# A change to a kernel

A Trainium2 kernel in raw Bass. Each change is traced through the code before it is run; then its result is given, and at the end why.

## The inputs

From the reference program:

~~~python
kernel_name = 'mk_adj_preln_d2_adj_r2_321b0d'
_drawn_inputs = setup_inputs
def setup_inputs(seed: int=0):
    np.random.seed(seed)
    _w = jnp.asarray
    def _rec_inputs():
        import jax
        import jax.numpy as jnp
        _gk = jax.random.key(seed)
        x = -0.0002928 + 1 * jax.random.normal(jax.random.fold_in(_gk, 1), (8, 1024, 128), jnp.float32)
        _a = jax.random.bernoulli(jax.random.fold_in(_gk, 2), 0.015625, (8, 1024, 1024))
        adj = _a.astype(jnp.int32)
        return (x, adj)
    x, adj = _rec_inputs()
    def _L0_gnn_setup():
        import jax, jax.numpy as jnp
        import numpy as np
        IN_F = 128
        OUT_F = 128
        ALPHA = 0.2
        def _xavier(key, shape, gain=1.414):
            fan_in, fan_out = (shape[0], shape[1])
            limit = gain * np.sqrt(6.0 / (fan_in + fan_out))
            return jax.random.uniform(key, shape, jnp.float32, -limit, limit)
        key = jax.random.key(seed)
        k1, k2, k3, k4 = jax.random.split(key, 4)
        B, N = (8, 1024)
        h = jax.random.normal(k1, (B, N, IN_F), jnp.float32)
        adj = jax.random.randint(k2, (B, N, N), 0, 2, jnp.int32)
        W = _xavier(k3, (IN_F, OUT_F))
        a = _xavier(k4, (2 * OUT_F, 1))
        return {'h': h, 'adj': adj, 'W': W, 'a': a}
    _L0_gnn_all = _L0_gnn_setup()
    _L0_gnn_in = {k: v for k, v in _L0_gnn_all.items() if k in ('W', 'a')}
    del _L0_gnn_all
    def _L1_gnn_setup():
        import jax, jax.numpy as jnp
        import numpy as np
        NEG_INF = -1000000000.0
        LEAKY_SLOPE = 0.2
        key = jax.random.key(seed)
        k1, k2, k3, k4 = jax.random.split(key, 4)
        B, N, D_in, D_out = (8, 1024, 128, 128)
        x = jax.random.normal(k1, (B, N, D_in), dtype=jnp.float32)
        adj_matrix = jax.random.randint(k2, (B, N, N), 0, 2, dtype=jnp.int32)
        W = jax.random.normal(k3, (D_out, D_in), dtype=jnp.float32) / np.sqrt(D_in)
        a = jax.random.normal(k4, (1, 2 * D_out), dtype=jnp.float32) / np.sqrt(2 * D_out)
        return {'x': x, 'adj_matrix': adj_matrix, 'W': W, 'a': a}
    _L1_gnn_all = _L1_gnn_setup()
    _L1_gnn_in = {k: v for k, v in _L1_gnn_all.items() if k in ('W', 'a')}
    del _L1_gnn_all
    return {'x': x, 'adj': adj, 'L0_gnn_W': _L0_gnn_in['W'], 'L0_gnn_a': _L0_gnn_in['a'], 'L1_gnn_W': _L1_gnn_in['W'], 'L1_gnn_a': _L1_gnn_in['a']}
def setup_inputs(seed=0):
    import zlib
    import numpy as np
    out = dict(_drawn_inputs(seed))
    spreads = {}
    factors = {}
    for name, (base, spread) in spreads.items():
        noise = np.random.default_rng([zlib.crc32(name.encode()), seed]).standard_normal(out[name].shape)
        drawn = base * np.exp(spread * noise) if base else spread * noise
        out[name] = jnp.asarray(drawn.astype(out[name].dtype))
    for name, factor in factors.items():
        out[name] = (out[name] * factor).astype(out[name].dtype)
    return out
~~~

## The kernel

This version passes the check below. Parts that the changes do not touch are left out, as marked.

~~~python
from contextlib import ExitStack
import concourse.bass as bass
from concourse import mybir
P = 128
F32 = mybir.dt.float32
I32 = mybir.dt.int32
ALU = mybir.AluOpType
ACT = mybir.ActivationFunctionType
AX_X = mybir.AxisListType.X
SLOPE = 0.2
EPS = 1e-5
EMPTY = 2.0 ** -112
Q_SCALE = 2.0 ** 80
def gat_two_layers(nc, x, adj, w0, w0t, a0, w1, w1t, a1, r_rows, out):
    B, T, _, N = adj.shape
    D = x.shape[2]
    C = D + 1
    E = D + 2
    BANK = 512
    NB = 3
    HALF = T // 2
    ADJ_SLOTS = 3
    LAST = 2 * B - 1
    LAST_SPLIT = T // 2
    WARM = (20, 2, 2, 3)
    EARLY_STATS = 6
    bank_of = [(i // NB, i % NB) for i in range(T)]
    tiles_in = [NB, NB, T - 2 * NB]
    stages = [(l, b) for l in range(2) for b in range(B)]
    stage_of = {lb: n for n, lb in enumerate(stages)}
    SPREAD = (1,)
# ... lines 32 to 34 left out
    with ExitStack() as ctx:
        def sb(name, shape, dt=F32):
            return ctx.enter_context(nc.sbuf_tensor(name, shape, dt))
        def ps(name, shape):
            return ctx.enter_context(nc.psum_tensor(name, shape, F32))
        def sem(name):
            return ctx.enter_context(nc.semaphore(name))
        ident = sb("ident", [P, P])
        neg_half = sb("neg_half", [P, T])
        gate = sb("gate", [P, 1])
        rT = sb("rT", [T, P])
        act_gate = sb("act_gate", [P, 1])
        w_ext = sb("w_ext", [P, 2, E])
        w_tr = sb("w_tr", [P, 2, D])
# ... lines 49 to 51 left out
        stats = sb("stats", [P, T, 6])
        mean2 = sb("mean2", [P, T])
        mdiff = sb("mdiff", [P, T])
        m2sum = sb("m2sum", [P, T])
        negmean = sb("negmean", [P, T])
        shift = sb("shift", [P, T])
        between = sb("between", [P, T])
        vareps = sb("vareps", [P, T])
# ... lines 60 to 70 left out
        args = sb("args", [P, 3, T])
        sqr = sb("sqr", [P, 2, 3, T])
        row_r = sb("row_r", [P, 2, N])
        uniform = sb("uniform", [P, 2, C])
        pbuf = sb("pbuf", [P, T, N])
        accs = sb("accs", [P, T, C])
        rec = sb("rec", [P, T])
# ... lines 78 to 81 left out
        tp = ps("tp", [P, 2 * BANK])
        HSUM0 = acc[:, NB - 1, 0:1]
        WA = (prj[:, 0, 0:2], acc[:, 1, 0:2])
        USUM = prj[:, NB - 1, tiles_in[-1] * E:tiles_in[-1] * E + D]
# ... lines 86 to 88 left out
        adj_in = [[sem(f"adj_in{s}_{t}") for t in range(T)] for s in range(ADJ_SLOTS)]
# ... lines 90 to 96 left out
        pool_halves = sem("pool_halves")
        pool_means = sem("pool_means")
# ... lines 99 to 103 left out
        hsum_ready = sem("hsum_ready")
        usum_done = sem("usum_done")
        q_rstd_ready = sem("q_rstd_ready")
        p_half = sem("p_half")
        sqr0_ready = sem("sqr0_ready")
        row0_ready = sem("row0_ready")
        r_spread = sem("r_spread")
# ... lines 111 to 113 left out
        bn_done = sem("bn_done")
        halves_done = sem("halves_done")
        mean_ready = sem("mean_ready")
        vareps_ready = sem("vareps_ready")
        rstd_ready = sem("rstd_ready")
        shift_ready = sem("shift_ready")
        xn_ready = sem("xn_ready")
        tr_done = sem("tr_done")
# ... lines 122 to 127 left out
        cmax_ready = sem("cmax_ready")
        z_ready = sem("z_ready")
        args_ready = sem("args_ready")
        sqr_ready = sem("sqr_ready")
        q_ready = sem("q_ready")
        r_turned = sem("r_turned")
        rT_ready = sem("rT_ready")
        r_written = sem("r_written")
        row_in = sem("row_in")
        p_ready = sem("p_ready")
# ... lines 138 to 151 left out
        def x3_at(b):
            return x_at(b).rearrange("p (t d) -> p t d", t=T)
        def adj_at(n, t):
            s = ((n % ADJ_SLOTS) * T + t) * N
            return adj_sb[:, s:s + N]
        def before_drain(n):
            return 4 if n == 1 else 2
        def spread_rows(m):
            return len([k for k in SPREAD if k < m])
        def loaded_rows(m):
            return len([k for k in range(1, m + 1) if k not in SPREAD])
        def xn_before(m):
            return T * m - HALF
        block = ctx.enter_context(nc.Block())
        @block.sync
        def _(sp):
            def load_x(b):
                sp.dma_start(x_at(b), xv[b]).then_inc(x_in[b], 16)
            def load_adj(n, t):
                if n >= ADJ_SLOTS:
                    sp.wait_ge(p_ready, T * (n - ADJ_SLOTS) + t + 1)
                sp.dma_start(adj_at(n, t), adj[stages[n][1], t]).then_inc(adj_in[n % ADJ_SLOTS][t], 16)
            def load_row(m):
                k = loaded_rows(m)
                sp.wait_ge(rT_ready, k)
                sp.dma_start(r_rows, rT[:, :]).then_inc(r_written, 16)
                sp.wait_ge(r_written, 16 * k)
                sp.dma_start(row_r[:, m % 2, :],
                             r_rows.rearrange("t p -> (t p)").partition_broadcast(P)
                             ).then_inc(row_in, 16)
            def store(b):
                sp.wait_ge(hp_free, stage_of[1, b] + 1)
                sp.dma_start(ov[b], x_at(b)).then_inc(out_stored[b], 16)
            sp.dma_start(x_sb[:, 0:HALF * D], xv[0][:, 0:HALF * D]).then_inc(x_half, 16)
            sp.dma_start(w_tr[:, 0, :], w0t).then_inc(w_in[0], 16)
            sp.dma_start(a_cols[:, 0, :], a0).then_inc(w_in[0], 16)
            sp.dma_start(w_ext[:, 0, 0:D], w0).then_inc(w_in[0], 16)
            load_x(1)
            for t in range(HALF):
                load_adj(0, t)
            load_x(2)
            for t in range(HALF, T):
                load_adj(0, t)
            for t in range(T):
                load_adj(1, t)
            load_x(3)
            for t in range(T):
                load_adj(2, t)
            for n in range(1, LAST):
                loads = n + 2 <= LAST
                if loads:
                    for t in range(3):
                        load_adj(n + 2, t)
                load_row(n + 1)
                if n + 3 < B:
                    load_x(n + 3)
                if loads:
                    for t in range(3, T):
                        load_adj(n + 2, t)
                if stages[n - 1][0] == 1:
                    store(stages[n - 1][1])
            store(B - 2)
            for k, (lo, hi) in enumerate(last_parts):
                sp.wait_ge(last_ready, k + 1)
                sp.dma_start(ov[B - 1][:, lo * D:hi * D],
                             x_at(B - 1)[:, lo * D:hi * D]).then_inc(out_stored[B - 1], 16)
            for b in range(B):
                sp.wait_ge(out_stored[b], 16 * (len(last_parts) if b == B - 1 else 1))
        @block.gpsimd
        def _(pool):
            def normaliser(m):
                pool.wait_ge(vareps_ready, m + 1)
                if m > 1:
                    pool.wait_ge(xn_ready, xn_before(m))
                nc.gpsimd.tensor_tensor(rstd[:, :], vareps[:, :], neg_half[:, :],
                                        ALU.pow).then_inc(rstd_ready, 1)
                pool.wait_ge(rstd_ready, m)
                nc.gpsimd.tensor_tensor(shift[:, :], negmean[:, :], rstd[:, :],
                                        ALU.mult).then_inc(shift_ready, 1)
            def variance(m):
                pool.wait_ge(bn_done, m + 1)
                nc.gpsimd.tensor_tensor(mdiff[:, :], stats[:, :, 1], stats[:, :, 4],
                                        ALU.subtract).then_inc(pool_halves, 1)
                nc.gpsimd.tensor_tensor(m2sum[:, :], stats[:, :, 2], stats[:, :, 5],
                                        ALU.add).then_inc(pool_halves, 1)
                pool.wait_ge(pool_halves, 3 * m + 2)
                nc.gpsimd.tensor_tensor(between[:, :], mdiff[:, :], mdiff[:, :],
                                        ALU.mult).then_inc(pool_means, 1)
                nc.gpsimd.tensor_scalar(m2sum[:, :], m2sum[:, :], D * EPS, 1.0 / D, ALU.add,
                                        ALU.mult).then_inc(pool_means, 1)
                pool.wait_ge(pool_means, 4 * m + 2)
                nc.gpsimd.tensor_scalar(between[:, :], between[:, :], 0.25, None,
                                        ALU.mult).then_inc(pool_means, 1)
                pool.wait_ge(pool_means, 4 * m + 3)
                nc.gpsimd.tensor_tensor(vareps[:, :], m2sum[:, :], between[:, :],
                                        ALU.add).then_inc(vareps_ready, 1)
            def centre(m):
                nc.gpsimd.tensor_tensor(mean2[:, :], stats[:, :, 1], stats[:, :, 4],
                                        ALU.add).then_inc(pool_halves, 1)
                pool.wait_ge(pool_halves, 3 * m)
                nc.gpsimd.tensor_scalar(negmean[:, :], mean2[:, :], -0.5, None,
                                        ALU.mult).then_inc(pool_means, 1)
            nc.gpsimd.memset(ident[:, :], 0.0).then_inc(const_set, 1)
            pool.wait_ge(const_set, 1)
            nc.gpsimd.affine_select(out=ident[:, :], in_=ident[:, :],
                                    compare_op=ALU.not_equal, fill=1.0, base=0,
                                    pattern=[[-1, P]], channel_multiplier=1).then_inc(const_set, 1)
            nc.gpsimd.memset(neg_half[:, :], -0.5).then_inc(const_set, 1)
            nc.gpsimd.memset(uniform[:, :, D:C], EMPTY * N).then_inc(const_set, 1)
            pool.wait_ge(const_set, 4)
            variance(0)
            pool.wait_ge(vareps_ready, 1)
            nc.gpsimd.tensor_tensor(rstd0[:, :], vareps[:, :], neg_half[:, :],
                                    ALU.pow).then_inc(rstd0_ready, 1)
            pool.wait_ge(rstd0_ready, 1)
            pool.wait_ge(xn_ready, HALF)
            pool.wait_ge(xn_dve, HALF)
            pool.wait_ge(bn_done, 2)
            centre(1)
            variance(1)
            for m in range(1, LAST + 1):
                normaliser(m)
        @block.scalar
        def _(act):
            def centre_first():
# ... lines 277 to 285 left out
            def copy_hsum_first():
                act.wait_ge(hsum_done, 1)
                nc.scalar.activation(hsum[:, :], HSUM0, ACT.Copy).then_inc(hsum_ready, 1)
            def copy_row_first():
                act.wait_ge(r_spread, 2)
                nc.scalar.activation(row_r[:, 0, N // 2:N], tp[:, N // 2:N],
                                     ACT.Copy).then_inc(row0_ready, 1)
                act.wait_ge(p_half, 1)
                nc.scalar.activation(row_r[:, 0, 0:N // 2], tp[:, 0:N // 2],
                                     ACT.Copy).then_inc(row0_ready, 1)
            def scale_wh_first(tiles):
                act.wait_ge(q_rstd_ready, 1)
                if tiles[-1] >= 2 * NB:
                    act.wait_ge(e_copied, 3)
                for t in tiles:
                    k, s = bank_of[t]
                    nc.scalar.activation(wh[:, 0, t, 0:D], prj[:, k, s * E:s * E + D], ACT.Copy,
                                         scale=q_rstd[:, t:t + 1]).then_inc(wh_ready, 1)
            def normalise(m):
                act.wait_ge(tr_done, m)
                act.wait_ge(shift_ready, m)
                nc.scalar.activation(act_gate[:, :], shift[:, 0:1], ACT.Copy)
                src = x3_at(stages[m][1])
                for t in range(T):
                    nc.scalar.activation(xn[:, t, :], src[:, t, :], ACT.Identity,
                                         bias=shift[:, t:t + 1],
                                         scale=rstd[:, t:t + 1]).then_inc(xn_ready, 1)
            def copy_hT(m):
                act.wait_ge(tr_done, m + 1)
                nc.scalar.activation(hT[:, :], tp[:, :], ACT.Relu,
                                     accum_out=hsum[:, :]).then_inc(hT_ready, 1)
            def exps(m):
                act.wait_ge(args_ready, m + 1)
                nc.scalar.activation(sqr[:, m % 2, :, :], args[:, :, :],
                                     ACT.Exp).then_inc(sqr_ready, 1)
                act.wait_ge(sqr_ready, m + 1)
                nc.scalar.mul(wh[:, m % 2, :, D], sqr[:, m % 2, 1, :], Q_SCALE).then_inc(q_ready, 1)
            def scale_wh(m, tiles=range(T)):
                act.wait_ge(q_ready, m + 1)
                for t in tiles:
                    k, s = bank_of[t]
                    nc.scalar.activation(wh[:, m % 2, t, 0:D], prj[:, k, s * E:s * E + D],
                                         ACT.Copy,
                                         scale=wh[:, m % 2, t, D:C]).then_inc(wh_ready, 1)
# ... lines 330 to 342 left out
                    cols = slice(h * (N // 2), (h + 1) * (N // 2))
                    nc.scalar.activation(row_r[:, m % 2, cols], tp[:, cols],
                                         ACT.Copy).then_inc(row_copied, 1)
            def copy_r(m):
                act.wait_ge(r_turned, loaded_rows(m))
                nc.scalar.activation(rT[:, :], tp[0:T, 0:P], ACT.Copy).then_inc(rT_ready, 1)
            def scale_accs(e):
                act.wait_ge(rec_ready, e + 1)
                for t in range(T):
                    op = nc.scalar.activation(hp[:, t, :], hp[:, t, :], ACT.Copy,
                                              scale=rec[:, t:t + 1])
                op.then_inc(hp_ready, 1)
            def elu_exp(e):
                l, b = stages[e]
                act.wait_ge(hp_ready, e + 1)
                if b > 0:
                    act.wait_ge(x1_ready, b)
                nc.scalar.activation(ex[:, :, :], hp, ACT.Exp).then_inc(ex_ready, 1)
                act.wait_ge(ex_ready, b + 1)
                nc.scalar.activation(ex[:, :, :], ex[:, :, :], ACT.Relu, bias=1.0,
                                     scale=-1.0).then_inc(elu_ready, 1)
# ... lines 364 to 376 left out
            exps_first()
            copy_hsum_first()
            scale_wh_first(range(1))
            copy_row_first()
            scale_wh_first(range(1, 3))
            normalise(1)
            scale_wh_first(range(3, T - 1))
            copy_hT(1)
            scale_wh_first(range(T - 1, T))
            normalise(2)
            exps(1)
            scale_wh(1, range(3))
            copy_row(1)
            scale_wh(1, range(3, T))
            copy_hT(2)
            for n in range(1, LAST + 1):
                elu = stages[n - 1][0] == 0
                if n == LAST:
                    seed_last()
                scale_accs(n - 1)
                if n < LAST:
                    exps(n + 1)
                    copy_r(n + 1)
                    elu_exp(n - 1) if elu else None
                    if n + 2 <= LAST:
                        normalise(n + 2)
                    scale_wh(n + 1)
                if n + 2 <= LAST:
                    copy_hT(n + 2)
        @block.vector
        def _(dve):
# ... lines 408 to 446 left out
            def statistics(m):
                l, b = stages[m]
                if l:
                    dve.wait_ge(x1_ready, b + 1)
                else:
                    dve.wait_ge(x_in[b], 16)
                dve.wait_ge(vareps_ready, m)
                nc.vector.memset(gate[:, :], 0.0)
                src = x3_at(b)
                for t in range(T):
                    st = nc.vector.bn_stats(stats[:, t, :], src[:, t, :])
                st.then_inc(bn_done, 1)
            def moments(m):
                dve.wait_ge(bn_done, m + 1)
                dve.wait_ge(shift_ready, m - 1)
                nc.vector.tensor_tensor(mdiff[:, :], stats[:, :, 1], stats[:, :, 4],
                                        ALU.subtract).then_inc(halves_done, 1)
                nc.vector.scalar_tensor_tensor(m2sum[:, :], stats[:, :, 2], D * EPS, stats[:, :, 5],
                                               ALU.add, ALU.add).then_inc(halves_done, 1)
                nc.vector.tensor_tensor(mean2[:, :], stats[:, :, 1], stats[:, :, 4],
                                        ALU.add).then_inc(halves_done, 1)
                dve.wait_ge(halves_done, 3 * m - 3)
                nc.vector.scalar_tensor_tensor(between[:, :], mdiff[:, :], 0.25, mdiff[:, :],
                                               ALU.mult, ALU.mult).then_inc(mean_ready, 1)
                nc.vector.tensor_scalar(negmean[:, :], mean2[:, :], -0.5, None,
                                        ALU.mult).then_inc(mean_ready, 1)
                dve.wait_ge(mean_ready, 2 * m - 2)
                nc.vector.scalar_tensor_tensor(vareps[:, :], m2sum[:, :], 1.0 / D, between[:, :],
                                               ALU.mult, ALU.add).then_inc(vareps_ready, 1)
            def copy_e_first():
# ... lines 477 to 492 left out
            def copy_e(m):
                dve.wait_ge(prj_done, m + 1)
                full = prj[:, 0:2, 0:NB * E].rearrange("p b (s e) -> p b s e", e=E)[:, :, :, D:E]
                nc.vector.tensor_copy(ecol[:, 0:2 * NB, :].rearrange("p (b s) e -> p b s e", b=2),
                                      full).then_inc(e_copied, 1)
                part = prj[:, 2, 0:tiles_in[2] * E].rearrange("p (s e) -> p s e", e=E)[:, :, D:E]
                nc.vector.tensor_copy(ecol[:, 2 * NB:T, :], part).then_inc(e_copied, 1)
                nc.vector.tensor_scalar(uniform[:, m % 2, 0:D], USUM, EMPTY, None,
                                        ALU.mult).then_inc(e_copied, 1)
                dve.wait_ge(e_copied, 3 * m + 3)
                nc.vector.tensor_reduce(emax[:, :], ecol[:, :, 1], AX_X, ALU.max).then_inc(emax_ready, 1)
# ... lines 504 to 516 left out
            def exp_args(m):
                dve.wait_ge(emax_spread, m + 1)
                nc.vector.tensor_reduce(cmax[:, :], tp[:, 0:P], AX_X, ALU.max).then_inc(cmax_ready, 1)
                dve.wait_ge(cmax_ready, m + 1)
                nc.vector.tensor_scalar(zrow[:, :], ecol[:, :, 0], cmax[:, 0:1], 0.0, ALU.add,
                                        ALU.max).then_inc(z_ready, 1)
                nc.vector.tensor_scalar(args[:, 0, :], ecol[:, :, 1], cmax[:, 0:1], 1.0 - SLOPE,
                                        ALU.subtract, ALU.mult)
                nc.vector.tensor_scalar(args[:, 1, :], ecol[:, :, 1], cmax[:, 0:1], SLOPE,
                                        ALU.subtract, ALU.mult)
                dve.wait_ge(z_ready, m + 1)
                nc.vector.tensor_scalar(args[:, 2, :], zrow[:, :], SLOPE - 1.0, None,
                                        ALU.mult).then_inc(args_ready, 1)
            def mask_half(cols, row):
                return nc.vector.scalar_tensor_tensor(pbuf[:, 0, cols], row, sqr[:, 0, 0, 0:1],
                                                      adj_at(0, 0)[:, cols], ALU.max, ALU.min)
            def masks_first():
                lo, hi = slice(0, N // 2), slice(N // 2, N)
                dve.wait_ge(adj_in[0][0], 16)
                dve.wait_ge(r_spread, 1)
                mask_half(lo, tp[:, lo]).then_inc(p_half, 1)
                dve.wait_ge(row0_ready, 1)
                mask_half(hi, row_r[:, 0, hi]).then_inc(p_ready, 1)
            def masks(n, tiles):
                for t in tiles:
                    dve.wait_ge(adj_in[n % ADJ_SLOTS][t], 16 * (n // ADJ_SLOTS + 1))
                    if n == 0:
                        dve.wait_ge(row0_ready, 2)
                    elif t == 0:
                        dve.wait_ge(p_used, n)
                        if n in SPREAD:
                            dve.wait_ge(row_copied, 2 * spread_rows(n) + 2)
                        else:
                            dve.wait_ge(row_in, 16 * loaded_rows(n))
                    nc.vector.scalar_tensor_tensor(pbuf[:, t, :], row_r[:, n % 2, :],
                                                   sqr[:, n % 2, 0, t:t + 1], adj_at(n, t),
                                                   ALU.max, ALU.min).then_inc(p_ready, 1)
# ... lines 554 to 563 left out
            def take_acc(e):
                for k in range(NB):
                    copy_acc(e, k)
                dve.wait_ge(acc_copied, NB * e + NB)
                nc.vector.reciprocal(rec[:, :], accs[:, :, D]).then_inc(rec_ready, 1)
# ... lines 569 to 578 left out
            def add_hp(b):
                e = stage_of[1, b]
                dve.wait_ge(hp_ready, e + 1)
                nc.vector.tensor_tensor(x3_at(b), hp, x3_at(b), ALU.add).then_inc(hp_free, 1)
# ... lines 583 to 616 left out
            nc.vector.tensor_tensor(q_rstd[:, :], wh[:, 0, :, D], rstd0[:, :],
                                    ALU.mult).then_inc(q_rstd_ready, 1)
            masks_first()
            uniform_first()
            masks(0, (1, 2, 3))
            statistics(2)
            moments(2)
            masks(0, (4,))
            copy_e(1)
            masks(0, (5,))
            exp_args(1)
            masks(0, (6, 7))
            for n in range(1, LAST):
                l, b = stages[n - 1]
                if n + 2 <= LAST:
                    statistics(n + 2)
                    moments(n + 2)
                k = before_drain(n)
                masks(n, range(k))
                take_acc(n - 1)
                copy_e(n + 1)
                masks(n, (k,))
                exp_args(n + 1)
                masks(n, range(k + 1, 6))
                if l == 0:
                    add_elu(b)
                    masks(n, (6,))
                    add_x(b)
                    masks(n, (7,))
                else:
                    add_hp(b)
                    masks(n, (6, 7))
            masks(LAST, range(before_drain(LAST)))
            take_acc(LAST - 1)
            masks(LAST, (2, 3, 4))
            add_hp(B - 2)
            masks(LAST, (5, 6, 7))
            last()
        @block.tensor
        def _(pe):
# ... lines 657 to 676 left out
            def transposes(m):
                if m == 1:
                    pe.wait_ge(p_ready, 1)
                    pe.wait_ge(row0_ready, 2)
                elif m - 1 in SPREAD:
                    pe.wait_ge(row_copied, 2 * spread_rows(m))
                else:
                    pe.wait_ge(rT_ready, loaded_rows(m - 1))
                pe.wait_ge(xn_ready, xn_before(m + 1))
                for t in range(T):
                    mm = turn(t)
                mm.then_inc(tr_done, 1)
# ... lines 689 to 710 left out
            def project(m):
                l = stages[m][0]
                pe.wait_ge(hT_ready, m + 1)
                pe.wait_ge(wh_ready, T * m)
                if m == 1:
                    pe.wait_ge(e_copied, 3)
                    pe.wait_ge(wext_ready[1], 1)
                for t, (k, s) in enumerate(bank_of):
                    nc.tensor.matmul(prj[:, k, s * E:(s + 1) * E], hT[:, t * P:(t + 1) * P],
                                     w_ext[:, l, :], start=(s == 0), stop=True,
                                     skip_group_check=True)
                nc.tensor.matmul(USUM, hsum[:, 0:1].to_broadcast([P, P]), w_ext[:, l, 0:D],
                                 start=False, stop=True, skip_group_check=True).then_inc(prj_done, 1)
            def spread_emax(m):
                pe.wait_ge(emax_ready, m + 1)
                nc.tensor.transpose(tp[:, 0:P], emax[:, 0:1].to_broadcast([P, P]),
                                    ident[:, :]).then_inc(emax_spread, 1)
            def spread_r_first():
                pe.wait_ge(sqr0_ready, 1)
                for t in range(T):
                    mm = nc.tensor.transpose(tp[:, t * P:(t + 1) * P],
                                             sqr[:, 0, 2, t:t + 1].to_broadcast([P, P]), ident[:, :])
                    if t % 4 == 3:
                        mm.then_inc(r_spread, 1)
            def spread_r(m):
                pe.wait_ge(sqr_ready, m + 1)
                for t in range(T):
                    mm = nc.tensor.transpose(tp[:, t * P:(t + 1) * P],
                                             sqr[:, m % 2, 2, t:t + 1].to_broadcast([P, P]),
                                             ident[:, :])
                    if t % 4 == 3:
                        mm.then_inc(row_spread, 1)
            def turn_r(m):
                pe.wait_ge(sqr_ready, m + 1)
                nc.tensor.transpose(tp[0:T, 0:P], sqr[:, m % 2, 2, :],
                                    ident[:, :]).then_inc(r_turned, 1)
            def place(n, i):
                if n < LAST:
                    return bank_of[i]
                return next((k, i - lo) for k, (lo, hi) in enumerate(last_parts) if lo <= i < hi)
# ... lines 751 to 753 left out
            def attend(n, tiles):
                for t in tiles:
                    if n == 0:
                        pe.wait_ge(wh_ready, t + 1)
                    elif t == 0:
                        pe.wait_ge(wh_ready, T * n + T)
                    halved = n == 0 and t == 0
                    if halved:
                        pe.wait_ge(p_half, 1)
                    else:
                        pe.wait_ge(p_ready, T * n + t + 1)
                    for i in range(T):
                        k, s = place(n, i)
                        if halved and i == T // 2:
                            pe.wait_ge(p_ready, 1)
                        if t == 0 and s == 0 and n > 0 and k < NB:
                            pe.wait_ge(acc_copied, NB * (n - 1) + k + 1)
                        if t == 0 and k >= NB:
                            pe.wait_ge(seeded_last, k - NB + 1)
                        mm = nc.tensor.matmul(sum_at(k, s), pbuf[:, t, i * P:(i + 1) * P],
                                              wh[:, n % 2, t, :],
                                              start=(t == 0 and s == 0 and k < NB),
                                              stop=(t == T - 1), skip_group_check=True)
                        if t == T - 1 and s == tiles_in[k] - 1:
                            mm.then_inc(acc_done, 1)
                    if n < LAST and t == before_drain(n + 1) - 1:
                        mm.then_inc(p_used, 1)
            def attend_last():
                for k, (lo, hi) in enumerate(last_parts):
# ... lines 783 to 798 left out
            keep_warm(WARM[3])
            spread_r_first()
            usum_first()
            attend(0, (0, 1))
            transposes(1)
            attend(0, (2,))
            project(1)
            attend(0, (3,))
            spread_emax(1)
            attend(0, (4,))
            spread_r(1)
            attend(0, (5, 6))
            transposes(2)
            attend(0, (7,))
            for n in range(1, LAST):
                project(n + 1)
                attend(n, (0,))
                spread_emax(n + 1)
                attend(n, (1,))
                turn_r(n + 1)
                attend(n, (2, 3, 4, 5))
                if n + 2 <= LAST:
                    transposes(n + 2)
                attend(n, (6, 7))
            attend(LAST, range(LAST_SPLIT))
            attend_last()
def kernel(x, adj, L0_gnn_W, L0_gnn_a, L1_gnn_W, L1_gnn_a):
# ... lines 826 to 840 left out
    for name, a in ins.items():
        a = np.ascontiguousarray(a)
        arrays[f"in_{name}"] = a
        aps.append(nc.dram_tensor(f"in_{name}", a.shape, mybir.dt.from_np(a.dtype),
                                  kind="ExternalInput").ap())
    r_rows = nc.dram_tensor("r_rows", (t, P), F32, kind="Internal").ap()
    res = nc.dram_tensor("out_x", x.shape, F32, kind="ExternalOutput").ap()
# ... lines 848 to 851 left out
~~~

## The check

Each version is built for the chip and then run in the instruction-level simulator with its race detector on. The run must end, and the outputs must be finite and agree with the reference within bounds. A version can fail by a data race, a semaphore race, a deadlock, NaN or inf, wrong values, a read of memory that it has not written, or a refusal by the build. The simulator fills memory that was never written with NaN and refuses most reads of bytes that still belong to an earlier tile.

## Change 1, to the kernel above

~~~diff
--- before.py
+++ after.py
@@ -24,6 +24,7 @@
     LAST_SPLIT = T // 2
     WARM = (20, 2, 2, 3)
     EARLY_STATS = 6
+    DRAIN = 2
     bank_of = [(i // NB, i % NB) for i in range(T)]
     tiles_in = [NB, NB, T - 2 * NB]
     stages = [(l, b) for l in range(2) for b in range(B)]
@@ -42,7 +43,6 @@
         ident = sb("ident", [P, P])
         neg_half = sb("neg_half", [P, T])
         gate = sb("gate", [P, 1])
-        rT = sb("rT", [T, P])
         act_gate = sb("act_gate", [P, 1])
         w_ext = sb("w_ext", [P, 2, E])
         w_tr = sb("w_tr", [P, 2, D])
@@ -71,6 +71,7 @@
         args = sb("args", [P, 3, T])
         sqr = sb("sqr", [P, 2, 3, T])
         row_r = sb("row_r", [P, 2, N])
+        row_by_node = sb("row_by_node", [P, N])
         uniform = sb("uniform", [P, 2, C])
         pbuf = sb("pbuf", [P, T, N])
         accs = sb("accs", [P, T, C])
@@ -104,7 +105,7 @@
         hsum_ready = sem("hsum_ready")
         usum_done = sem("usum_done")
         q_rstd_ready = sem("q_rstd_ready")
-        p_half = sem("p_half")
+        p_part = sem("p_part")
         sqr0_ready = sem("sqr0_ready")
         row0_ready = sem("row0_ready")
         r_spread = sem("r_spread")
@@ -130,8 +131,7 @@
         args_ready = sem("args_ready")
         sqr_ready = sem("sqr_ready")
         q_ready = sem("q_ready")
-        r_turned = sem("r_turned")
-        rT_ready = sem("rT_ready")
+        row_sorted = sem("row_sorted")
         r_written = sem("r_written")
         row_in = sem("row_in")
         p_ready = sem("p_ready")
@@ -154,8 +154,8 @@
         def adj_at(n, t):
             s = ((n % ADJ_SLOTS) * T + t) * N
             return adj_sb[:, s:s + N]
-        def before_drain(n):
-            return 4 if n == 1 else 2
+        def pool_round(m):
+            return m if m < 2 else m - 1
         def spread_rows(m):
             return len([k for k in SPREAD if k < m])
         def loaded_rows(m):
@@ -173,12 +173,14 @@
                 sp.dma_start(adj_at(n, t), adj[stages[n][1], t]).then_inc(adj_in[n % ADJ_SLOTS][t], 16)
             def load_row(m):
                 k = loaded_rows(m)
-                sp.wait_ge(rT_ready, k)
-                sp.dma_start(r_rows, rT[:, :]).then_inc(r_written, 16)
+                line = r_rows.rearrange("t p -> (t p)")
+                sp.wait_ge(sqr_ready, m + 1)
+                sp.dma_start(line.rearrange("(p t) -> p t", t=T),
+                             sqr[:, m % 2, 2, :]).then_inc(r_written, 16)
                 sp.wait_ge(r_written, 16 * k)
-                sp.dma_start(row_r[:, m % 2, :],
-                             r_rows.rearrange("t p -> (t p)").partition_broadcast(P)
-                             ).then_inc(row_in, 16)
+                if k > 1:
+                    sp.wait_ge(row_sorted, k - 1)
+                sp.dma_start(row_by_node[:, :], line.partition_broadcast(P)).then_inc(row_in, 16)
             def store(b):
                 sp.wait_ge(hp_free, stage_of[1, b] + 1)
                 sp.dma_start(ov[b], x_at(b)).then_inc(out_stored[b], 16)
@@ -192,9 +194,10 @@
             load_x(2)
             for t in range(HALF, T):
                 load_adj(0, t)
+            load_x(3)
             for t in range(T):
                 load_adj(1, t)
-            load_x(3)
+            load_x(4)
             for t in range(T):
                 load_adj(2, t)
             for n in range(1, LAST):
@@ -203,8 +206,8 @@
                     for t in range(3):
                         load_adj(n + 2, t)
                 load_row(n + 1)
-                if n + 3 < B:
-                    load_x(n + 3)
+                if n + 4 < B:
+                    load_x(n + 4)
                 if loads:
                     for t in range(3, T):
                         load_adj(n + 2, t)
@@ -219,6 +222,31 @@
                 sp.wait_ge(out_stored[b], 16 * (len(last_parts) if b == B - 1 else 1))
         @block.gpsimd
         def _(pool):
+            def centre(m):
+                pool.wait_ge(bn_done, m + 1)
+                nc.gpsimd.tensor_tensor(mean2[:, :], stats[:, :, 1], stats[:, :, 4],
+                                        ALU.add).then_inc(pool_halves, 1)
+                pool.wait_ge(pool_halves, 3 * pool_round(m))
+                nc.gpsimd.tensor_scalar(negmean[:, :], mean2[:, :], -0.5, None,
+                                        ALU.mult).then_inc(pool_means, 1)
+            def variance(m):
+                k = pool_round(m)
+                pool.wait_ge(bn_done, m + 1)
+                nc.gpsimd.tensor_tensor(mdiff[:, :], stats[:, :, 1], stats[:, :, 4],
+                                        ALU.subtract).then_inc(pool_halves, 1)
+                nc.gpsimd.tensor_tensor(m2sum[:, :], stats[:, :, 2], stats[:, :, 5],
+                                        ALU.add).then_inc(pool_halves, 1)
+                pool.wait_ge(pool_halves, 3 * k + 2)
+                nc.gpsimd.tensor_tensor(between[:, :], mdiff[:, :], mdiff[:, :],
+                                        ALU.mult).then_inc(pool_means, 1)
+                nc.gpsimd.tensor_scalar(m2sum[:, :], m2sum[:, :], D * EPS, 1.0 / D, ALU.add,
+                                        ALU.mult).then_inc(pool_means, 1)
+                pool.wait_ge(pool_means, 4 * k + 2)
+                nc.gpsimd.tensor_scalar(between[:, :], between[:, :], 0.25, None,
+                                        ALU.mult).then_inc(pool_means, 1)
+                pool.wait_ge(pool_means, 4 * k + 3)
+                nc.gpsimd.tensor_tensor(vareps[:, :], m2sum[:, :], between[:, :],
+                                        ALU.add).then_inc(vareps_ready, 1)
             def normaliser(m):
                 pool.wait_ge(vareps_ready, m + 1)
                 if m > 1:
@@ -228,29 +256,6 @@
                 pool.wait_ge(rstd_ready, m)
                 nc.gpsimd.tensor_tensor(shift[:, :], negmean[:, :], rstd[:, :],
                                         ALU.mult).then_inc(shift_ready, 1)
-            def variance(m):
-                pool.wait_ge(bn_done, m + 1)
-                nc.gpsimd.tensor_tensor(mdiff[:, :], stats[:, :, 1], stats[:, :, 4],
-                                        ALU.subtract).then_inc(pool_halves, 1)
-                nc.gpsimd.tensor_tensor(m2sum[:, :], stats[:, :, 2], stats[:, :, 5],
-                                        ALU.add).then_inc(pool_halves, 1)
-                pool.wait_ge(pool_halves, 3 * m + 2)
-                nc.gpsimd.tensor_tensor(between[:, :], mdiff[:, :], mdiff[:, :],
-                                        ALU.mult).then_inc(pool_means, 1)
-                nc.gpsimd.tensor_scalar(m2sum[:, :], m2sum[:, :], D * EPS, 1.0 / D, ALU.add,
-                                        ALU.mult).then_inc(pool_means, 1)
-                pool.wait_ge(pool_means, 4 * m + 2)
-                nc.gpsimd.tensor_scalar(between[:, :], between[:, :], 0.25, None,
-                                        ALU.mult).then_inc(pool_means, 1)
-                pool.wait_ge(pool_means, 4 * m + 3)
-                nc.gpsimd.tensor_tensor(vareps[:, :], m2sum[:, :], between[:, :],
-                                        ALU.add).then_inc(vareps_ready, 1)
-            def centre(m):
-                nc.gpsimd.tensor_tensor(mean2[:, :], stats[:, :, 1], stats[:, :, 4],
-                                        ALU.add).then_inc(pool_halves, 1)
-                pool.wait_ge(pool_halves, 3 * m)
-                nc.gpsimd.tensor_scalar(negmean[:, :], mean2[:, :], -0.5, None,
-                                        ALU.mult).then_inc(pool_means, 1)
             nc.gpsimd.memset(ident[:, :], 0.0).then_inc(const_set, 1)
             pool.wait_ge(const_set, 1)
             nc.gpsimd.affine_select(out=ident[:, :], in_=ident[:, :],
@@ -266,10 +271,10 @@
             pool.wait_ge(rstd0_ready, 1)
             pool.wait_ge(xn_ready, HALF)
             pool.wait_ge(xn_dve, HALF)
-            pool.wait_ge(bn_done, 2)
-            centre(1)
-            variance(1)
             for m in range(1, LAST + 1):
+                if m != 2:
+                    centre(m)
+                    variance(m)
                 normaliser(m)
         @block.scalar
         def _(act):
@@ -286,12 +291,13 @@
             def copy_hsum_first():
                 act.wait_ge(hsum_done, 1)
                 nc.scalar.activation(hsum[:, :], HSUM0, ACT.Copy).then_inc(hsum_ready, 1)
-            def copy_row_first():
-                act.wait_ge(r_spread, 2)
-                nc.scalar.activation(row_r[:, 0, N // 2:N], tp[:, N // 2:N],
-                                     ACT.Copy).then_inc(row0_ready, 1)
-                act.wait_ge(p_half, 1)
-                nc.scalar.activation(row_r[:, 0, 0:N // 2], tp[:, 0:N // 2],
+            def copy_row_first(h):
+                if h == 0:
+                    act.wait_ge(p_part, 2)
+                else:
+                    act.wait_ge(p_ready, 1)
+                cols = slice(h * (N // 2), (h + 1) * (N // 2))
+                nc.scalar.activation(row_r[:, 0, cols], tp[:, cols],
                                      ACT.Copy).then_inc(row0_ready, 1)
             def scale_wh_first(tiles):
                 act.wait_ge(q_rstd_ready, 1)
@@ -301,12 +307,13 @@
                     k, s = bank_of[t]
                     nc.scalar.activation(wh[:, 0, t, 0:D], prj[:, k, s * E:s * E + D], ACT.Copy,
                                          scale=q_rstd[:, t:t + 1]).then_inc(wh_ready, 1)
-            def normalise(m):
-                act.wait_ge(tr_done, m)
-                act.wait_ge(shift_ready, m)
-                nc.scalar.activation(act_gate[:, :], shift[:, 0:1], ACT.Copy)
+            def normalise(m, tiles=range(T)):
+                if tiles[0] == 0:
+                    act.wait_ge(tr_done, m)
+                    act.wait_ge(shift_ready, m)
+                    nc.scalar.activation(act_gate[:, :], shift[:, 0:1], ACT.Copy)
                 src = x3_at(stages[m][1])
-                for t in range(T):
+                for t in tiles:
                     nc.scalar.activation(xn[:, t, :], src[:, t, :], ACT.Identity,
                                          bias=shift[:, t:t + 1],
                                          scale=rstd[:, t:t + 1]).then_inc(xn_ready, 1)
@@ -343,9 +350,13 @@
                     cols = slice(h * (N // 2), (h + 1) * (N // 2))
                     nc.scalar.activation(row_r[:, m % 2, cols], tp[:, cols],
                                          ACT.Copy).then_inc(row_copied, 1)
-            def copy_r(m):
-                act.wait_ge(r_turned, loaded_rows(m))
-                nc.scalar.activation(rT[:, :], tp[0:T, 0:P], ACT.Copy).then_inc(rT_ready, 1)
+            def sort_row(m):
+                k = loaded_rows(m)
+                act.wait_ge(row_in, 16 * k)
+                act.wait_ge(p_ready, T * (m - 1))
+                nc.scalar.activation(row_r[:, m % 2, :].rearrange("q (t p) -> q t p", t=T),
+                                     row_by_node[:, :].rearrange("q (p t) -> q t p", t=T),
+                                     ACT.Copy).then_inc(row_sorted, 1)
             def scale_accs(e):
                 act.wait_ge(rec_ready, e + 1)
                 for t in range(T):
@@ -377,17 +388,19 @@
             exps_first()
             copy_hsum_first()
             scale_wh_first(range(1))
-            copy_row_first()
-            scale_wh_first(range(1, 3))
+            copy_row_first(0)
+            scale_wh_first(range(1, 2))
+            copy_row_first(1)
+            scale_wh_first(range(2, 3))
             normalise(1)
             scale_wh_first(range(3, T - 1))
             copy_hT(1)
             scale_wh_first(range(T - 1, T))
-            normalise(2)
+            normalise(2, range(6))
             exps(1)
-            scale_wh(1, range(3))
+            normalise(2, range(6, T))
             copy_row(1)
-            scale_wh(1, range(3, T))
+            scale_wh(1)
             copy_hT(2)
             for n in range(1, LAST + 1):
                 elu = stages[n - 1][0] == 0
@@ -396,11 +409,15 @@
                 scale_accs(n - 1)
                 if n < LAST:
                     exps(n + 1)
-                    copy_r(n + 1)
-                    elu_exp(n - 1) if elu else None
+                    if elu:
+                        elu_exp(n - 1)
                     if n + 2 <= LAST:
                         normalise(n + 2)
-                    scale_wh(n + 1)
+                    early = T // 2 if elu else T
+                    scale_wh(n + 1, range(early))
+                    sort_row(n + 1)
+                    if early < T:
+                        scale_wh(n + 1, range(early, T))
                 if n + 2 <= LAST:
                     copy_hT(n + 2)
         @block.vector
@@ -465,12 +482,12 @@
                                                ALU.add, ALU.add).then_inc(halves_done, 1)
                 nc.vector.tensor_tensor(mean2[:, :], stats[:, :, 1], stats[:, :, 4],
                                         ALU.add).then_inc(halves_done, 1)
-                dve.wait_ge(halves_done, 3 * m - 3)
+                dve.wait_ge(halves_done, 3)
                 nc.vector.scalar_tensor_tensor(between[:, :], mdiff[:, :], 0.25, mdiff[:, :],
                                                ALU.mult, ALU.mult).then_inc(mean_ready, 1)
                 nc.vector.tensor_scalar(negmean[:, :], mean2[:, :], -0.5, None,
                                         ALU.mult).then_inc(mean_ready, 1)
-                dve.wait_ge(mean_ready, 2 * m - 2)
+                dve.wait_ge(mean_ready, 2)
                 nc.vector.scalar_tensor_tensor(vareps[:, :], m2sum[:, :], 1.0 / D, between[:, :],
                                                ALU.mult, ALU.add).then_inc(vareps_ready, 1)
             def copy_e_first():
@@ -527,16 +544,24 @@
                 dve.wait_ge(z_ready, m + 1)
                 nc.vector.tensor_scalar(args[:, 2, :], zrow[:, :], SLOPE - 1.0, None,
                                         ALU.mult).then_inc(args_ready, 1)
-            def mask_half(cols, row):
-                return nc.vector.scalar_tensor_tensor(pbuf[:, 0, cols], row, sqr[:, 0, 0, 0:1],
-                                                      adj_at(0, 0)[:, cols], ALU.max, ALU.min)
             def masks_first():
-                lo, hi = slice(0, N // 2), slice(N // 2, N)
                 dve.wait_ge(adj_in[0][0], 16)
-                dve.wait_ge(r_spread, 1)
-                mask_half(lo, tp[:, lo]).then_inc(p_half, 1)
-                dve.wait_ge(row0_ready, 1)
-                mask_half(hi, row_r[:, 0, hi]).then_inc(p_ready, 1)
+                dve.wait_ge(sqr_ready, 1)
+                for q in range(4):
+                    cols = slice(q * (N // 4), (q + 1) * (N // 4))
+                    if q % 2 == 0:
+                        dve.wait_ge(r_spread, q // 2 + 1)
+                    nc.vector.scalar_tensor_tensor(
+                        pbuf[:, 0, cols], tp[:, cols], sqr[:, 0, 0, 0:1], adj_at(0, 0)[:, cols],
+                        ALU.max, ALU.min).then_inc(p_part if q < 3 else p_ready, 1)
+                dve.wait_ge(adj_in[0][1], 16)
+                for h in range(2):
+                    cols = slice(h * (N // 2), (h + 1) * (N // 2))
+                    dve.wait_ge(row0_ready, h + 1)
+                    nc.vector.scalar_tensor_tensor(
+                        pbuf[:, 1, cols], row_r[:, 0, cols], sqr[:, 0, 0, 1:2],
+                        adj_at(0, 1)[:, cols],
+                        ALU.max, ALU.min).then_inc(p_part if h == 0 else p_ready, 1)
             def masks(n, tiles):
                 for t in tiles:
                     dve.wait_ge(adj_in[n % ADJ_SLOTS][t], 16 * (n // ADJ_SLOTS + 1))
@@ -547,7 +572,7 @@
                         if n in SPREAD:
                             dve.wait_ge(row_copied, 2 * spread_rows(n) + 2)
                         else:
-                            dve.wait_ge(row_in, 16 * loaded_rows(n))
+                            dve.wait_ge(row_sorted, loaded_rows(n))
                     nc.vector.scalar_tensor_tensor(pbuf[:, t, :], row_r[:, n % 2, :],
                                                    sqr[:, n % 2, 0, t:t + 1], adj_at(n, t),
                                                    ALU.max, ALU.min).then_inc(p_ready, 1)
@@ -618,26 +643,23 @@
                                     ALU.mult).then_inc(q_rstd_ready, 1)
             masks_first()
             uniform_first()
-            masks(0, (1, 2, 3))
+            masks(0, (2, 3))
             statistics(2)
             moments(2)
-            masks(0, (4,))
+            masks(0, (4, 5))
             copy_e(1)
-            masks(0, (5,))
+            masks(0, (6,))
             exp_args(1)
-            masks(0, (6, 7))
+            masks(0, (7,))
+            statistics(3)
             for n in range(1, LAST):
                 l, b = stages[n - 1]
-                if n + 2 <= LAST:
-                    statistics(n + 2)
-                    moments(n + 2)
-                k = before_drain(n)
-                masks(n, range(k))
+                masks(n, range(DRAIN))
                 take_acc(n - 1)
                 copy_e(n + 1)
-                masks(n, (k,))
+                masks(n, (DRAIN,))
                 exp_args(n + 1)
-                masks(n, range(k + 1, 6))
+                masks(n, range(DRAIN + 1, 6))
                 if l == 0:
                     add_elu(b)
                     masks(n, (6,))
@@ -646,9 +668,11 @@
                 else:
                     add_hp(b)
                     masks(n, (6, 7))
-            masks(LAST, range(before_drain(LAST)))
+                if n + 3 <= LAST:
+                    statistics(n + 3)
+            masks(LAST, range(DRAIN))
             take_acc(LAST - 1)
-            masks(LAST, (2, 3, 4))
+            masks(LAST, range(DRAIN, 5))
             add_hp(B - 2)
             masks(LAST, (5, 6, 7))
             last()
@@ -681,7 +705,7 @@
                 elif m - 1 in SPREAD:
                     pe.wait_ge(row_copied, 2 * spread_rows(m))
                 else:
-                    pe.wait_ge(rT_ready, loaded_rows(m - 1))
+                    pe.wait_ge(cmax_ready, m)
                 pe.wait_ge(xn_ready, xn_before(m + 1))
                 for t in range(T):
                     mm = turn(t)
@@ -740,10 +764,6 @@
                                              ident[:, :])
                     if t % 4 == 3:
                         mm.then_inc(row_spread, 1)
-            def turn_r(m):
-                pe.wait_ge(sqr_ready, m + 1)
-                nc.tensor.transpose(tp[0:T, 0:P], sqr[:, m % 2, 2, :],
-                                    ident[:, :]).then_inc(r_turned, 1)
             def place(n, i):
                 if n < LAST:
                     return bank_of[i]
@@ -757,15 +777,19 @@
                         pe.wait_ge(wh_ready, t + 1)
                     elif t == 0:
                         pe.wait_ge(wh_ready, T * n + T)
-                    halved = n == 0 and t == 0
-                    if halved:
-                        pe.wait_ge(p_half, 1)
-                    else:
+                    in_parts = n == 0 and t < 2
+                    if not in_parts:
                         pe.wait_ge(p_ready, T * n + t + 1)
                     for i in range(T):
                         k, s = place(n, i)
-                        if halved and i == T // 2:
+                        if in_parts and t == 0 and i in (0, 2, 4):
+                            pe.wait_ge(p_part, i // 2 + 1)
+                        if in_parts and t == 0 and i == 6:
                             pe.wait_ge(p_ready, 1)
+                        if in_parts and t == 1 and i == 0:
+                            pe.wait_ge(p_part, 4)
+                        if in_parts and t == 1 and i == 4:
+                            pe.wait_ge(p_ready, 2)
                         if t == 0 and s == 0 and n > 0 and k < NB:
                             pe.wait_ge(acc_copied, NB * (n - 1) + k + 1)
                         if t == 0 and k >= NB:
@@ -776,7 +800,7 @@
                                               stop=(t == T - 1), skip_group_check=True)
                         if t == T - 1 and s == tiles_in[k] - 1:
                             mm.then_inc(acc_done, 1)
-                    if n < LAST and t == before_drain(n + 1) - 1:
+                    if n < LAST and t == DRAIN - 1:
                         mm.then_inc(p_used, 1)
             def attend_last():
                 for k, (lo, hi) in enumerate(last_parts):
@@ -799,24 +823,22 @@
             keep_warm(WARM[3])
             spread_r_first()
             usum_first()
-            attend(0, (0, 1))
+            attend(0, (0, 1, 2))
             transposes(1)
-            attend(0, (2,))
+            attend(0, (3,))
             project(1)
-            attend(0, (3,))
+            attend(0, (4,))
             spread_emax(1)
-            attend(0, (4,))
+            attend(0, (5,))
             spread_r(1)
-            attend(0, (5, 6))
+            attend(0, (6,))
             transposes(2)
             attend(0, (7,))
             for n in range(1, LAST):
                 project(n + 1)
                 attend(n, (0,))
                 spread_emax(n + 1)
-                attend(n, (1,))
-                turn_r(n + 1)
-                attend(n, (2, 3, 4, 5))
+                attend(n, (1, 2, 3, 4, 5))
                 if n + 2 <= LAST:
                     transposes(n + 2)
                 attend(n, (6, 7))
~~~

### Trace

1. The hunks, in order.
 - `DRAIN = 2` replaces `before_drain`; SBUF `rT` goes and `row_by_node` [P, N] comes.
 - Semaphore `p_half` becomes `p_part`; `r_turned` and `rT_ready` become `row_sorted`; `pool_round` is added.
 - `load_row` sends `sqr` straight to `r_rows`, then broadcasts into `row_by_node`; x loads move one batch earlier.
 - Pool computes `centre`/`variance` for every m except 2.
 - ACT: `copy_row_first(h)`, split `normalise(2)`, `sort_row` replaces `copy_r`.
 - DVE: fixed counts in `moments`; quartered tile 0 and halved tile 1 in `masks_first`; `statistics(3)` before the loop and `statistics(n + 3)` at the end of iteration n.
 - PE: `transposes` waits on `cmax_ready`; `turn_r` goes; `attend` waits by parts; `p_used` after t=1.

2. Space. `row_by_node` adds 4 KiB per partition. Known or implied large tensors: adjacency 3·8·4 = 96, `pbuf` 32, x 32, `wh` 8, `row_r` 8, new 4, `accs`, `xn`, `hT`, `ex` about 4 each, small ones about 5. That is near 201 KiB against about 208 usable by the Trainium skill's SBUF page. The declarations are partly left out, so this is an estimate; nothing printed shows an overflow.

3. Pool counters. `variance(0)`: halves reach 2 (wait 2); means reach 2, then 3 (waits 2, 3). m=1, round 1: centre takes halves to 3 (wait 3), variance to 5 (wait 5); means 4, then 6 (wait 6), then 7 (wait 7). m=3, round 2: halves 6, 8; means 8, 10, 11; waits 6, 8, 10, 11. m=15, round 14: waits 42, 44, 58, 59, equal to the sums. No early pass: the wait for 4k+2 also includes the `negmean` increment, so `normaliser` reads a finished `negmean`.

4. DVE keeps m=2 only. `halves_done` gets three and is awaited at 3, `mean_ready` two at 2; these equal the old expressions at m=2. `vareps_ready` then becomes 3, which `normaliser(2)` needs.

5. Does `centre(3)` overwrite scratch still in use by DVE or by `normaliser(2)`? Pool has passed `vareps_ready` ≥ 3, whose producer follows DVE's `mean_ready` wait, so `mean2`, `mdiff`, `m2sum` are free. `vareps` was read by `pow`, closed by the wait `rstd_ready` 2. `negmean` is read by the shift op and rewritten after `pool_halves` 6, from a later Pool operation; the affected elements belong to the same Q7 core, and the GPSIMD queue is per-core FIFO by the Trainium skill's TensorE page. Closed.

6. `stats` reuse. `statistics(m)` waits `vareps_ready` m. For m=3 that follows `moments(2)`; for m=4 it follows `variance(3)`, all of whose stats reads are behind Pool waits. Loop n=1..12 supplies m=4..15, so `bn_done` reaches 16 as m=15 needs. Inputs: x3 and x4 load up front, `load_x(n + 4)` supplies 5..7 at n=1..3. Layer 1, m=8 at n=5 needs `x1_ready` 1, given by `add_x(0)` at n=1 (body unseen).

7. Could Pool and DVE block each other? DVE's `statistics(4)` waits for `variance(3)`; Pool first does `normaliser(2)`, needing `xn_ready` 12 from `normalise(1)`. For general m, `variance(m)` sits behind `normaliser(m-1)`, needing `normalise(m-2)`, from ACT iteration m-4, while DVE waits at the end of iteration m-2. No cycle.

8. First row. PE fills `tp` tiles 0..3 (bank 0), `r_spread` 1; tiles 4..7 (bank 1), 2. DVE quarters 0, 1 read bank 0; quarters 2, 3 wait 2 and read bank 1. ACT's h=0 copy waits `p_part` 2, so it reads bank 0 while DVE reads bank 1; h=1 waits `p_ready` 1, after quarter 3. No two engines share a bank. `transposes(1)` waits `p_ready` 1 and `row0_ready` 2, covering all readers.

9. Part counts: quarters give `p_part` 1, 2, 3 and `p_ready` 1; tile 1 gives `p_part` 4 and `p_ready` 2. `attend` at t=0 waits 1, 2, 3 and `p_ready` 1 before i=0, 2, 4, 6, each i being 128 columns and each quarter 256. At t=1 it waits 4 before i=0 and `p_ready` 2 before i=4. `load_adj(3,1)` waits `p_ready` 2, the final reader of that slot. Total for stage 0 stays 8.

10. Does the start deadlock? ACT's copies sit after `scale_wh_first(range(1))`, fed by `q_rstd_ready` before `masks_first`. DVE tile 1 waits for those copies only. `uniform_first` is left out; its PE producer `usum_first` precedes `attend`. `project(1)` needs `wh_ready` 8 and `hT_ready` 2, both ahead of ACT's `normalise(2)`. Masks 4 and 5 precede `copy_e(1)`, mask 6 precedes `exp_args(1)`; PE attends 4, 5 around `spread_emax(1)`, needing no later mask. `exps(1)` now sits between the `normalise(2)` parts; `transposes(2)` waits `xn_ready` 20 and comes after `spread_r(1)`. The order completes.

11. Row values. `line` position p·8+t receives `sqr[p,2,t]`; `sort_row` writes `row_r[q, t·128+p]` from that position, the same order as the old `rT[t,p]`. Both ACT operands have partition first and element steps after it, legal in SBUF.

12. Row counts and reuse. m=2: k=1, `sqr_ready` 3, `r_written` 16, `row_in` 16, `row_sorted` 1; `masks(2)` waits 1. m=3: `row_sorted` ≥ 1 before overwriting `row_by_node`. m=15: k=14, `row_in` 224. Is `r_rows` rewritten during the prior broadcast? The rewrite waits `exps(m)`, later on ACT than `sort_row(m-1)`, which waited for that broadcast's full `row_in`. Is `sqr[:, m%2]` rewritten during its DMA? `exps(m+2)` is later on ACT than `sort_row(m)`, behind `row_in`, itself behind `r_written`. `row_r` slot reuse: `p_ready` T·(m-1) covers every mask of stage m-2; 8 for m=2.

13. Steady-state cycle through SP? `load_row(n+1)` follows adjacency waits up to `p_ready` 8(n-1)+3 and a store for stage n-2, all from DVE iteration n-1 or earlier. That iteration needs `sort_row(n-1)` and ACT's `scale_accs`/`elu_exp`, ahead of `sort_row(n)`. No return edge.

14. Reuse of `pbuf` and `tp`. Masks 0 and 1 of n wait `p_used` n, signalled after t=1 of n-1; masks from 2 follow `take_acc(n-1)` (whose `copy_acc` wait is unseen). `tp`: `transposes(n+2)` waits `cmax_ready` n+2, the reduction in `exp_args(n+1)`, now the last reader; `spread_emax` follows `project`, which waited for `copy_hT`. At the end ACT has waited `args_ready` 16, so a `seed_last` use of `tp` would be ordered too.

15. Weighing: no fault found. The riskiest new access is `row_by_node` and `r_rows` reuse across iterations, closed by `sp.wait_ge(row_sorted, k - 1)` and `act.wait_ge(row_in, 16 * k)`. Residual doubt is in left-out bodies and the space estimate. The forecast is a pass.

Verdict before the run: it passes the check (chance of passing: 85 in 100).

### Result

The version passed the check. It also gave the right result on a Trainium2 chip.

## Why change 1 passed

A near version failed with a data race:

~~~text
PsumBankConflict: PSUM bank conflict (core 0): DVE READ(tp) and the earlier PE WRITE(tp) both use PSUM bank 6, partitions 0-31, and nothing orders them: the earlier instruction is PE instruction #56 and engine DVE is only synchronized with PE instructions through #54.
Prior Instruction I-2373 :  PE Matmult out=[dt.float32@tp_set+384:[[1024, 128], [1, 128]]] in=[dt.float32@ident_set:[[128, 128], [1, 128]], dt.float32@sqr_set+19:[[48, 128], [0, 128]]] start_tensor_calc=True stop_tensor_calc=True is_transpose=True tile_size=(128, 128) tile_position=(0, 0)  update:S[r_spread]++1
[cut]
~~~

From that version to this one (the hunks that bear on the fault; 3 others are left out):

~~~diff
--- before.py
+++ after.py
@@ -292,10 +292,11 @@
                 act.wait_ge(hsum_done, 1)
                 nc.scalar.activation(hsum[:, :], HSUM0, ACT.Copy).then_inc(hsum_ready, 1)
-            def copy_row_first():
-                act.wait_ge(r_spread, 4)
-                nc.scalar.activation(row_r[:, 0, N // 2:N], tp[:, N // 2:N],
-                                     ACT.Copy).then_inc(row0_ready, 1)
-                act.wait_ge(p_part, 2)
-                nc.scalar.activation(row_r[:, 0, 0:N // 2], tp[:, 0:N // 2],
+            def copy_row_first(h):
+                if h == 0:
+                    act.wait_ge(p_part, 2)
+                else:
+                    act.wait_ge(p_ready, 1)
+                cols = slice(h * (N // 2), (h + 1) * (N // 2))
+                nc.scalar.activation(row_r[:, 0, cols], tp[:, cols],
                                      ACT.Copy).then_inc(row0_ready, 1)
             def scale_wh_first(tiles):
@@ -547,8 +550,17 @@
                 for q in range(4):
                     cols = slice(q * (N // 4), (q + 1) * (N // 4))
-                    dve.wait_ge(r_spread, q + 1)
+                    if q % 2 == 0:
+                        dve.wait_ge(r_spread, q // 2 + 1)
                     nc.vector.scalar_tensor_tensor(
                         pbuf[:, 0, cols], tp[:, cols], sqr[:, 0, 0, 0:1], adj_at(0, 0)[:, cols],
                         ALU.max, ALU.min).then_inc(p_part if q < 3 else p_ready, 1)
+                dve.wait_ge(adj_in[0][1], 16)
+                for h in range(2):
+                    cols = slice(h * (N // 2), (h + 1) * (N // 2))
+                    dve.wait_ge(row0_ready, h + 1)
+                    nc.vector.scalar_tensor_tensor(
+                        pbuf[:, 1, cols], row_r[:, 0, cols], sqr[:, 0, 0, 1:2],
+                        adj_at(0, 1)[:, cols],
+                        ALU.max, ALU.min).then_inc(p_part if h == 0 else p_ready, 1)
             def masks(n, tiles):
                 for t in tiles:
@@ -744,5 +755,5 @@
                     mm = nc.tensor.transpose(tp[:, t * P:(t + 1) * P],
                                              sqr[:, 0, 2, t:t + 1].to_broadcast([P, P]), ident[:, :])
-                    if t % 2 == 1:
+                    if t % 4 == 3:
                         mm.then_inc(r_spread, 1)
             def spread_r(m):
~~~

The easiest place to break was the first attention row, where PE, DVE and ACT all use `tp`. A bank holds 512 fp32 columns, so `tp` tiles 0 to 3 share one. The rule, from the Trainium skill's PSUM page and from the message, is that two engines must be ordered per bank and quadrant, not per column.

In the near version `spread_r_first` incremented on `t % 2 == 1` and DVE waited `q + 1`. Quarter 0 therefore started after tile 1, while PE could still write tile 3 into the same bank. The message shows this: the PE write is at `tp_set+384` (tile 3 starts at 3·128), PE is #56, and DVE is synchronized only through #54, which fits tile 1.

Here the increment stands on `t % 4 == 3`, and `dve.wait_ge(r_spread, q // 2 + 1)` under `if q % 2 == 0` holds each pair of quarters until its whole bank is written.

The ACT side is closed as well. `act.wait_ge(p_part, 2)` and `act.wait_ge(p_ready, 1)` put each copy after DVE's two quarters in that bank. In the near version `act.wait_ge(r_spread, 4)` left the upper copy unordered with DVE quarters 2 and 3; no message shown reports that pair (not run).

The trace in hindsight. Step 8 decided it: each DVE quarter waits for its full bank, and each ACT copy waits for the DVE reads of its bank. Step 15 ranked `row_by_node` and `r_rows` reuse as riskiest, while the near failure lay in the bank sharing that step 8 had closed.

Two steps have false words. Step 10 says "DVE tile 1 waits for those copies only"; it also waits `dve.wait_ge(adj_in[0][1], 16)`, a load that SP issues without a wait, so the step's conclusion stands. Step 1: "Pool computes `centre`/`variance` for every m except 2"; m=0 gets only `variance(0)`, and the loop runs both for m=1 and 3 to 15. The counts in step 3 already use that, and they recount correctly.

Step 2 (space, partly from unseen declarations), steps 6, 10 and 14 (`add_x`, `uniform_first`, `copy_acc`, `seed_last`) rested on left-out lines. The result settles that the build fits and that these caused no failure in the check.

To carry over. When a PSUM consumer is split into pieces smaller than a bank, check that its wait covers every other engine's earlier write or read in the whole bank and quadrant, not only in the columns it reads.
